# A change to a kernel

A Trainium2 kernel in raw Bass. Each change is traced through the code before it is run; then its result is given, and at the end why.

## The inputs

The reference program's inputs, by name, type and shape:

~~~text
L0_attn_x: float32 [16, 256, 128]
L0_attn_Wqkv: float32 [128, 3072]
L0_attn_Wout: float32 [1024, 128]
L0_attn_bout: float32 [128]
L0_ffn_ln1_w: float32 [128]
L0_ffn_ln2_w: float32 [128]
L0_ffn_wqkv: float32 [192, 128]
L0_ffn_wo: float32 [128, 128]
L0_ffn_gate_w: float32 [8, 128]
L0_ffn_w13: float32 [8, 512, 128]
L0_ffn_w2: float32 [8, 128, 256]
L1_attn_Wq: float32 [128, 1024]
L1_attn_Wk: float32 [128, 1024]
L1_attn_Wv: float32 [128, 1024]
L1_attn_Wg: float32 [128, 1024]
L1_attn_bg: float32 [1024]
L1_attn_Wo: float32 [1024, 128]
L1_attn_ln1_w: float32 [128]
L1_attn_ln1_b: float32 [128]
L1_attn_ln2_w: float32 [128]
L1_attn_ln2_b: float32 [128]
L1_attn_W1: float32 [128, 512]
L1_attn_b1: float32 [512]
L1_attn_W2: float32 [512, 128]
L1_attn_b2: float32 [128]
L1_ffn_Wg: float32 [128, 8]
L1_ffn_bg: float32 [8]
L1_ffn_W1: float32 [8, 128, 512]
L1_ffn_b1: float32 [8, 512]
L1_ffn_W2: float32 [8, 512, 128]
L1_ffn_b2: float32 [8, 128]
~~~

## The kernel

This version passes the check below. Parts that the changes do not touch are left out, as marked.

~~~python
from contextlib import ExitStack
import concourse.bass as bass
import numpy as np
from concourse import mybir
B, N, D = 16, 256, 128
P = 128
NT = N // P
H, DH = 16, 64
NP = H // 2
INNER = H * DH
NHF, NKV, HD = 16, 4, 8
GR = NHF // NKV
E = 8
# ... lines 14 to 18 left out
V0 = DH + 1
NEG = -3.0e38
HB = B // 2
CAP = HB * N
TPE = CAP // P
NTB, TB = 42, 6
NTD, TD, TF = 24, 3, 5
# ... lines 26 to 33 stand in the diff
def uses_in_order(stages):
    names = []
    def tile_step(u):
        count = tiles_in(stages)[0]
        if u < count:
            names.append(f"tx{u}")
        if count and 1 <= u <= count:
            names.append(f"th{u - 1}")
        if count and 2 <= u <= count + 1:
            names.append(f"ty{u - 2}")
    def first_z():
        if "P" in stages:
            names.append("zT")
        if "C" in stages:
            names.append("rank1")
# ... lines 49 to 127 left out
def psum_plan():
    plans, uses, nxt, total = [], [], 0, [0] * RING
    for stages, times in SEGMENTS:
# ... lines 131 to 137 left out
        plans.append(plan)
        uses.append(n)
# ... lines 140 to 142 left out
TILE_STEPS = (("tile", "loaded"), ("tile", "out"), ("tile", "stored"))
PER = {
    "H": {"act_chain": 2, "dve_chain": 6, "ln0_rstd": 1, "ln0_stat": 1, "rms0_rstd": 1, "rms0_stat": 1, "x_ready": 1, "xn_ready": 1,
# ... lines 146 to 151 stand in the diff
    "C": {"a_ready": 2, "act_chain": 6, "at3_ready": 2, "cd_ready": 1, "counted1": 1, "dve_chain": 18,
          "gelu_half": 2, "intra_done": 1, "kd_part": 3, "kd_ready": 1, "ks": 4,
          "ln2_rstd": 1, "ln2_stat": 1, "qd_part": 3, "qd_ready": 1, "qn_part": 3, "qn_ready": 1,
          "recC_ready": 1, "recC_stored": 1, "rk_ready": 1, "rq_ready": 4, "rows1_free": 1, "scattered1": 1, "slots1_ready": 1,
          "ssk_ready": 1, "z2_ready": 1},
    "D": {**{f"{name}{s}_{what}": 1 for s in range(TD) for name, what in TILE_STEPS}},
    "F": {"dve_chain": B, "out_ready": B, "sgE_ready": B, **{f"{name}{s}_{what}": len(range(s, NTD, TF)) for s in range(TF) for name, what in TILE_STEPS}},
# ... lines 159 to 161 left out
def build(nc, A, out, debug=None):
# ... lines 163 to 166 left out
    with ctx:
# ... lines 168 to 184 left out
        cols = sb("cols", [P, 48])
# ... lines 186 to 190 left out
        ident = sb("ident", [P, P])
# ... lines 192 to 212 left out
        big = sb("big", [P, 2 * INNER + NT * H * V0 + 2 * INNER])
# ... lines 214 to 230 left out
        tx = sb("tx", [P, TB, D])
        txT = sb("txT", [P, TB, P])
        tg = sb("tg", [P, TD * F1])
        ty = sb("ty", [P, TB, D])
        recA = sb("recA", [P, REC_A])
# ... lines 236 to 239 left out
        recC = sb("recC", [P, REC_C])
# ... lines 241 to 246 left out
        tab = sb("tab", [1, 4, 2 * NTB], dt.int32)
# ... lines 248 to 261 left out
        wB = [wt[:, s * WB:(s + 1) * WB] for s in range(TB)]
        wD = [wt[:, s * WD:(s + 1) * WD] for s in range(TD)]
# ... lines 264 to 281 left out
        v_tok = big[:, 2 * INNER:2 * INNER + NT * H * V0].rearrange("p (t h v) -> p t h v", t=NT, v=V0)
# ... lines 283 to 308 left out
        XR = [nc.dram_tensor(f"rows{h}", (ROWS, D), f32).ap() for h in range(2)]
        YR = [nc.dram_tensor(f"outs{h}", (ROWS, D), f32).ap() for h in range(2)]
        KA = nc.dram_tensor("keepA", (B, P, REC_A), f32).ap()
        KC = nc.dram_tensor("keepC", (B, P, REC_C), f32).ap()
        sems = {}
        def sem(name):
            if name not in sems:
                sems[name] = ctx.enter_context(nc.semaphore(name))
            return sems[name]
        for b in range(RING):
            sem(f"bank{b}_full"), sem(f"bank{b}_free")
        now = {}
        def segment(n, i):
            now.update(n=n, i=i, plan=PLANS[n], stages=SEGMENTS[n][0], count={})
        def rows_before(stage):
            return sum(times for stages, times in SEGMENTS[:now["n"]] if stage in stages)
        def row(stage):
            return now["i"] + rows_before(stage)
        def turns(stage):
            return HB - 1 if stage == "B" else HB
        def half(stage):
            return rows_before(stage) // turns(stage)
        def all_given(name, by=1, first=0):
            return sem(name), sum(times * in_body(stages, name) for stages, times in SEGMENTS[:now["n"] + 1]) * by + first
        def bank(use):
            return psum[:, now["plan"][use][0], :]
        def given(name, n=1, by=1):
            before = sum(times * in_body(stages, name) for stages, times in SEGMENTS[:now["n"]])
            return sem(name), now["i"] * (in_body(now["stages"], name) * by) + (before + n) * by
# ... lines 338 to 355 left out
        def checked():
            for name, n in now["count"].items():
                assert n == in_body(now["stages"], name), (now["stages"], name, n)
        def kd_b16(i):
            return reg[0:1, i * 512:(i + 1) * 512].bitcast(b16)
        blk = ctx.enter_context(nc.Block())
        NLOAD, NFIRST, ZEROS = [0], [0], 5
        @blk.sync
        def _(sp):
            def load_first(dst, src):
                NFIRST[0] += 1
                sp.dma_start(dst, src).then_inc(sem("first_weights"), 16)
# ... lines 368 to 377 stand in the diff
            load_first(wv9[:, :], A["wv9"])
            load_first(wout0, A["wout0"])
            load_first(boutb[:, :], A["bout"].partition_broadcast(P))
            load_first(identb[:, :], A["identb"])
            load_first(cmask[:, :, :], A["cmask"])
            load_first(woR, A["woR"])
            load_first(gateT[:, :], A["gateT"])
            load_first(iota8[:, :], A["iota8"])
            load_first(lowb[:, :], A["lowb"])
            load_first(onesb[:, :], A["onesb"])
            load_first(rconst[:, :], A["rconst"])
# ... lines 389 to 397 left out
            sp.wait_ge(sem("bg_split"), 1)
            for i in range(3):
                sp.dma_start(bg3[i:i + 1, :], kd_b16(i)).then_inc(sem("bg3_ready"), 16)
            sp.sem_inc(sem("stored"), 16)
            sp.wait_ge(sem("zeros"), ZEROS)
            for buffer in XR + YR:
                sp.dma_start(buffer[E * CAP:].rearrange("(p r) d -> p (r d)", p=P), zero_rows[:, 0:10 * D]).then_inc(sem("later_zeros"), 16)
            for s in range(TB):
# ... lines 406 to 429 stand in the diff
                sp.sem_inc(sem("zero_turn"), 1)
                for e in range(E):
                    part = XR[0][e * CAP:(e + 1) * CAP].rearrange("(n p r) d -> n p (r d)", n=HB, p=P)
                    sp.dma_start(part[g], zero_rows[:, 0:2 * D]).then_inc(sem("rows_zeroed"), 16)
                for buffer in (XR[1], YR[0], YR[1]):
                    part = buffer[0:E * CAP].rearrange("(n p r) d -> n p (r d)", n=HB, p=P)
                    sp.dma_start(part[g], zero_rows).then_inc(sem("later_zeros"), 16)
            def last_tiles():
                rows, outs, places = XR[1].rearrange("(j p) d -> j p d", p=P), YR[1].rearrange("(j p) d -> j p d", p=P), []
                def load(j):
                    s, n = j % TF, j // TF
                    sp.wait_ge(*given(f"tile{s}_out", n + 1))
                    where = sp.value_load(tab[0:1, 3, j:j + 1], min_val=0, max_val=ROWS // P - 1)
                    expert = sp.value_load(tab[0:1, 3, NTB + j:NTB + j + 1], min_val=0, max_val=E - 1)
                    places.append(where)
                    sp.dma_start(wF[s], A["wD"][expert]).then_inc(sem(f"tile{s}_loaded"), 16)
                    sp.dma_start(tx[:, s, :], rows[where]).then_inc(sem(f"tile{s}_loaded"), 16)
                def store(n):
                    sp.wait_ge(*given("out_ready", n + 1))
                    where = kept_C[n // HB][:, n % HB, 0:NT * D].rearrange("p (t d) -> p t d", t=NT)
                    sp.dma_start(out[n].rearrange("(t p) d -> p t d", p=P), where).then_inc(sem("stored"), 16)
                for j in range(TF):
                    load(j)
                sp.wait_ge(*all_given("recC_ready"))
                sp.dma_start(KC[B - 1], recC[:, :]).then_inc(sem("recC_stored"), 16)
                for s in range(TF):
                    sp.wait_ge(*given(f"tile{s}_stored", 1, 16))
                sp.wait_ge(*all_given("recC_stored", 16, 16))
                sp.sem_inc(sem("kept"), 1)
                for j in range(NTD):
                    s, n = j % TF, j // TF
                    sp.wait_ge(*given(f"tile{s}_out", n + 2))
                    sp.dma_start(outs[places[j]], ty[:, s, :]).then_inc(sem(f"tile{s}_stored"), 16)
                    if j + TF < NTD:
                        load(j + TF)
                    if j >= HB and j % 2 == 0:
                        store((j - HB) // 2)
                for s in range(TF):
                    sp.wait_ge(*all_given(f"tile{s}_stored", 16, 16))
                sp.sem_inc(sem("kept"), 1)
                for n in range(HB, B):
                    store(n)
            def body():
                stages = now["stages"]
                if "H" in stages and now["n"]:
                    sp.wait_ge(*given("x_free", 0))
# ... lines 476 to 485 stand in the diff
                if now["n"] == 5:
# ... lines 487 to 502 stand in the diff
                n = now["n"]
# ... lines 504 to 519 stand in the diff
                    body()
                else:
                    with sp.Fori(0, times) as i:
                        segment(n, i)
# ... lines 524 to 526 left out
            sp.wait_ge(sem("stored"), 16 * (B + 1))
        @blk.gpsimd
        def _(g):
            g.memset(kvb[:, :, :], 0.0).then_inc(sem("zeros"), 1)
            g.memset(v9[:, :, :, :], 0.0).then_inc(sem("zeros"), 1)
            g.memset(ones32[:, :], 1.0).then_inc(sem("zeros"), 1)
            g.memset(mneg[:, :, :], 0.0).then_inc(sem("zeros"), 1)
            g.memset(zero_rows, 0.0).then_inc(sem("zeros"), 1)
            g.sem_inc(sem("rows1_free"), 1)
            g.sem_inc(sem("h2_free"), 1)
            def scatter():
                rows = XR[half("G")]
                g.wait_ge(*given("slots_ready"))
                g.sem_inc(sem("pool_turn"), 1)
                if now["n"] == 2:
                    g.wait_ge(sem("rows_zeroed"), (now["i"] + 1) * 16 * E)
                    g.sem_inc(sem("pool_turn"), 1)
                for t in range(NT):
                    for k in range(2):
                        c = 2 * t + k
                        nc.gpsimd.indirect_dma_start(rows, bass.IndirectOffsetOnAxis(ap=slotsA[:, c:c + 1], axis=0), h2[:, t, :], None).then_inc(sem("scattered"), 16)
                g.wait_ge(*given("scattered", 1, 64))
                g.sem_inc(sem("h2_free"), 1)
            def first_rows():
# ... lines 551 to 553 left out
                g.sem_inc(sem("pool_turn"), 1)
                g.dma_start(inA[:, :], KA[row("P")]).then_inc(sem("inA_ready"), 16)
                g.dma_start(xC[:, :, :], A["x"][row("P")].rearrange("(t p) d -> p t d", p=P)).then_inc(sem("inA_ready"), 16)
                g.wait_ge(*given("inA_ready", 1, 32))
                g.sem_inc(sem("pool_turn"), 1)
                for t in range(NT):
                    for k in range(2):
                        c = 2 * t + k
                        nc.gpsimd.indirect_dma_start(yg[:, k, t, :], None, YR[half("P")], bass.IndirectOffsetOnAxis(ap=slots_in[:, c:c + 1], axis=0)).then_inc(sem("yg_ready"), 16)
            def attention1():
                g.wait_ge(*given("slots1_ready"))
                g.sem_inc(sem("pool_turn"), 1)
                for t in range(NT):
                    nc.gpsimd.indirect_dma_start(XR[half("C")], bass.IndirectOffsetOnAxis(ap=slotsC[:, t:t + 1], axis=0), xn1[:, t, :], None).then_inc(sem("scattered1"), 16)
                g.wait_ge(*given("scattered1", 1, 32))
                g.sem_inc(sem("rows1_free"), 1)
            def outputs():
                for h in range(2):
                    g.dma_start(kept_C[h], KC[h * HB:(h + 1) * HB].rearrange("n p f -> p n f")).then_inc(sem(f"kept{h}_in"), 16)
                for h in range(2):
                    g.wait_ge(sem(f"kept{h}_in"), 16)
                    if h:
                        g.wait_ge(sem("kept"), 4)
                    for n in range(HB):
                        slots_in = kept_C[h][:, n, 2 * NT * D:REC_C].bitcast(dt.uint32)
                        for t in range(NT):
                            nc.gpsimd.indirect_dma_start(mixed[h][:, n, t * D:(t + 1) * D], None, YR[h],
                                                         bass.IndirectOffsetOnAxis(ap=slots_in[:, t:t + 1], axis=0)).then_inc(sem(f"mixed{h}_in"), 16)
            def body():
                if now["stages"] == "GP":
                    first_rows()
                if "G" in now["stages"]:
# ... lines 586 to 588 left out
                if "C" in now["stages"]:
                    attention1()
                if "F" in now["stages"]:
                    outputs()
                checked()
            def ahead():
# ... lines 595 to 609 stand in the diff
                ahead()
                if times == 1:
                    segment(n, 0)
                    body()
# ... lines 614 to 620 left out
        def _(pe):
            mm = nc.tensor.matmul
            def tr(dst, src, idn=None):
                k = src.shape[0]
# ... lines 625 to 632 stand in the diff
                if not count:
                    return
                if u < count:
                    s = u % slots
                    pe.wait_ge(*given(f"tile{s}_loaded", u // slots + 1, 32))
                    pe.wait_ge(*emptied(f"tx{u}"))
                    tr(bank(f"tx{u}")[:, 0:P], tx[:, s, :]).then_inc(*fills(f"tx{u}"))
                if 1 <= u <= count:
                    j, s = u - 1, (u - 1) % slots
                    pe.wait_ge(*read_out(f"tx{j}"))
                    pe.wait_ge(*emptied(f"th{j}"))
                    view = wB if "B" in stages else wF if "F" in stages else wD
                    for c in range(4):
                        last = mm(bank(f"th{j}")[:, c * P:(c + 1) * P], view[s][:, c * P:(c + 1) * P], txT[:, s, :], start=True, stop=True)
                    last.then_inc(*fills(f"th{j}"))
                if 2 <= u <= count + 1:
                    j, s = u - 2, (u - 2) % slots
                    pe.wait_ge(*read_out(f"th{j}"))
                    pe.wait_ge(*emptied(f"ty{j}"))
# ... lines 652 to 655 left out
                    last.then_inc(*fills(f"ty{j}"))
# ... lines 657 to 709 left out
            def attention0():
# ... lines 711 to 748 left out
                def numerators(t):
                    if t == 0:
                        for j in range(4):
                            pe.wait_ge(*read_out(f"kv{j}"))
                        pe.sem_inc(sem("tiles_open"), 1)
# ... lines 754 to 766 left out
                def weighted(t):
                    pe.wait_ge(*emptied(f"pn{t}"))
                    pe.wait_ge(*emptied(f"pd{t}"))
                    pe.sem_inc(sem("tiles_open"), 1)
# ... lines 771 to 869 left out
            def attention1():
# ... lines 871 to 894 left out
                for t in range(NT):
                    for c in range(2):
                        pe.wait_ge(*emptied(f"tv{t}{c}"))
                        mm(bank(f"tv{t}{c}"), zT[:, t * P:(t + 1) * P], lqkvg[:, 2 * INNER + c * 512:2 * INNER + (c + 1) * 512], start=True, stop=True).then_inc(*fills(f"tv{t}{c}"))
# ... lines 899 to 905 left out
                for t in range(NT):
                    for c in range(2):
                        pe.wait_ge(*emptied(f"s{t}{c}"))
                    pe.sem_inc(sem("tiles_open"), 1)
# ... lines 910 to 926 left out
                for chunks in ((0, 1), (2,)):
                    for n in chunks:
                        pe.wait_ge(*emptied(f"st{n}"))
                    pe.sem_inc(sem("tiles_open"), 1)
# ... lines 931 to 940 left out
                for hh in range(2):
                    for ch in range(2):
                        pe.wait_ge(*emptied(f"o{ch}{hh}"))
                    pe.sem_inc(sem("tiles_open"), 1)
# ... lines 945 to 955 left out
                pe.sem_inc(sem("tiles_open"), 1)
# ... lines 957 to 999 left out
            def body():
# ... lines 1001 to 1004 left out
                else:
# ... lines 1006 to 1009 left out
                    for u in range(tiles_in(now["stages"])[0] + 2):
                        tile_step(u)
                        if "G" in now["stages"] and u == 1:
# ... lines 1013 to 1018 left out
                    first_qk("lk", INNER)
                if now["n"] == 5:
                    pe.wait_ge(sem("weights2"), 16 * 3)
                if now["n"] == 1:
# ... lines 1023 to 1028 stand in the diff
                else:
                    with pe.Fori(0, times) as i:
                        segment(n, i)
                        body()
        @blk.scalar
        def _(act):
            af = nc.scalar.activation
            def rstd(name, src, dst, scale, bias):
                act.wait_ge(*given(f"{name}_stat"))
# ... lines 1038 to 1044 stand in the diff
                af(dst, src, ACT.Exp, scale=-1.0).then_inc(*signals("act_chain"))
                act.wait_ge(*chained("act_chain"))
                af(dst, dst, ACT.Ln, bias=1.0).then_inc(*signals("act_chain"))
                act.wait_ge(*chained("act_chain"))
                af(dst, dst, ACT.Exp, scale=-1.0).then_inc(*signals(ready))
            def tile_step(u):
                stages = now["stages"]
                count, slots = tiles_in(stages)
                if not count:
                    return
                if u < count:
                    act.wait_ge(*filled(f"tx{u}"))
                    scale = cols[:, 1:2] if "B" in stages else 1.0
                    af(txT[:, u % slots, :], bank(f"tx{u}")[:, 0:P], ACT.Copy, scale=scale).then_inc(*frees(f"tx{u}"))
                if 1 <= u <= count:
# ... lines 1060 to 1083 left out
            def first_k():
# ... lines 1085 to 1090 left out
                act.sem_inc(*signals("kT_ready"))
# ... lines 1092 to 1112 left out
            def h2_turned():
# ... lines 1114 to 1116 left out
                af(hT[:, :], bank("hT")[:, 0:N], ACT.Copy, scale=cols[:, 1:2]).then_inc(*frees("hT"))
# ... lines 1118 to 1122 left out
            def attention0():
# ... lines 1124 to 1136 left out
                for t in range(NT):
                    for c in range(2):
                        act.wait_ge(*filled(f"v{t}{c}"))
                        af(v_tok[:, t, 8 * c:8 * c + 8, 0:DH], bank(f"v{t}{c}").rearrange("p (h d) -> p h d", d=DH), ACT.Copy).then_inc(*frees(f"v{t}{c}"))
# ... lines 1141 to 1173 left out
            def attention1():
# ... lines 1175 to 1193 left out
                for t in range(NT):
                    for c in range(2):
                        act.wait_ge(*filled(f"d{t}{c}"))
                        af(pbd[:, t, c, :, :], bank(f"d{t}{c}").rearrange("p (a n) -> p a n", a=NP), ACT.Exp, scale=-1.0 / DH).then_inc(*frees(f"d{t}{c}"))
# ... lines 1198 to 1233 left out
            def output(n):
                h, m = n // HB, n % HB
                act.wait_ge(sem(f"mixed{h}_in"), 16 * NT * HB)
                af(mixed[h][:, m, :], mixed[h][:, m, :], ACT.Silu).then_inc(*signals("sgE_ready"))
            def body():
# ... lines 1239 to 1242 left out
                else:
# ... lines 1244 to 1246 left out
                    for u in range(tiles_in(now["stages"])[0] + 2):
# ... lines 1248 to 1250 left out
                        if last and HB <= u < NTD and u % 2 == 0:
                            output((u - HB) // 2)
# ... lines 1253 to 1261 left out
                    if last:
                        for n in range(HB, B):
                            output(n)
                if now["n"] == 1:
# ... lines 1266 to 1272 stand in the diff
                    body()
                else:
                    with act.Fori(0, times) as i:
# ... lines 1276 to 1278 left out
        def _(dve):
# ... lines 1280 to 1292 left out
            def normed(dst, src, name, ready=None):
                stats(src, name)
                dve.wait_ge(*given(f"{name}_rstd"))
                for t in range(NT):
                    ins = v.tensor_scalar(dst[:, t, :], src[:, t, :], small[:, 2 * t:2 * t + 1], small[:, 4 + t:5 + t], ALU.subtract, ALU.mult)
                    if t == NT - 1 and ready:
                        ins.then_inc(*signals(ready))
                    else:
                        ins.then_inc(*signals("dve_chain"))
# ... lines 1302 to 1323 stand in the diff
            lg = small[:, 160:176].rearrange("p (t e) -> p t e", t=NT)
            m8 = small[:, 176:192].rearrange("p (t e) -> p t e", t=NT)
            idf = small[:, 192:208].rearrange("p (t e) -> p t e", t=NT)
            io = iota8[:, :].rearrange("p (o e) -> p o e", o=1).to_broadcast([P, NT, E])
            oh1 = small[:, 256:272].rearrange("p (t e) -> p t e", t=NT)
            def tile_step(u):
                stages = now["stages"]
                count, slots = tiles_in(stages)
                if not count:
                    return
                if 1 <= u <= count and "B" in stages:
# ... lines 1335 to 1340 left out
                if 2 <= u <= count + 1:
                    j, s = u - 2, (u - 2) % slots
                    dve.wait_ge(*filled(f"ty{j}"))
                    dve.wait_ge(*given(f"tile{s}_stored", j // slots + 1, 16))
                    if "B" in stages:
                        v.tensor_copy(ty[:, s, :], bank(f"ty{j}")[:, 0:D]).then_inc(*frees(f"ty{j}"))
                    else:
                        v.tensor_tensor(ty[:, s, :], bank(f"ty{j}")[:, 0:D], (wF if "F" in stages else wD)[s][:, 8 * P + 4:], ALU.add).then_inc(*frees(f"ty{j}"))
                    dve.wait_ge(*read_out(f"ty{j}"))
                    dve.sem_inc(*signals(f"tile{s}_out"))
# ... lines 1351 to 1363 left out
            def rows_given():
# ... lines 1365 to 1368 left out
                v.tensor_copy(slotsA, rt[:, 64:68]).then_inc(*signals("slots_ready"))
            def restart(carried):
                resets[0] += 1
                v.tensor_copy(cnt[:, carried, :], ebase).then_inc(sem("counts_reset"), 1)
                dve.wait_ge(sem("counts_reset"), resets[0])
            def table(carried, which):
                n = [0]
                def step(ins):
                    n[0] += 1
                    ins.then_inc(sem("table_chain"), 1)
                    tables[0] += 1
                    dve.wait_ge(sem("table_chain"), tables[0])
                count, tiles, ends = tabw[:, 2, 0:E], tabw[:, 2, E:2 * E], tabw[:, 2, 2 * E:3 * E]
# ... lines 1382 to 1401 left out
                v.tensor_copy(tab[:, which, NTB:2 * NTB], filled_no).then_inc(sem("table_ready"), 1)
            tables, resets = [0], [0]
            def first_sum():
# ... lines 1405 to 1407 left out
                for k in range(2):
                    for t in range(NT):
                        ins = v.scalar_tensor_tensor(out=acc[:, t, :], in0=yg[:, k, t, :], scalar=gw_in[:, 2 * t + k:2 * t + k + 1],
# ... lines 1411 to 1416 left out
            def first_x1():
# ... lines 1418 to 1428 left out
                dve.sem_inc(*signals("inA_free"))
# ... lines 1430 to 1451 left out
            def z_inputs():
# ... lines 1453 to 1456 left out
                v.tensor_scalar(xT[:, 1, :], bank("zT")[:, N:2 * N], cols[:, 2:3], cols[:, 40:41], ALU.mult, ALU.add).then_inc(*frees("zT"))
            def head_stats():
                if "H" not in now["stages"]:
                    return
                dve.wait_ge(*given("x_ready", 1, 16))
                stats(x, "ln0")
            def head_norm():
# ... lines 1464 to 1470 left out
                dve.sem_inc(*signals("x_free"))
# ... lines 1472 to 1539 left out
            def attention0():
# ... lines 1541 to 1548 left out
                def maxima_added(t):
                    dve.wait_ge(*filled(f"mT{t}"))
                    for r in range(GR):
                        ts = slice(t * P, (t + 1) * P)
                        ins = v.scalar_tensor_tensor(out=qr[:, r, ts], in0=bank(f"mT{t}")[:, 0:P], scalar=cols[:, 44 + r:45 + r], in1=qr[:, r, ts], op0=ALU.mult, op1=ALU.add)
# ... lines 1554 to 1556 left out
                def queries(pair):
                    for j in (2 * pair, 2 * pair + 1):
                        dve.wait_ge(*read_out(f"q{j}"))
                        s = slice(2 * j, 2 * j + 2)
                        ins = v.scalar_tensor_tensor(out=qt[:, s, :], in0=e_q[:, s, :], scalar=1.0, in1=qt[:, s, :], op0=ALU.min, op1=ALU.add)
                        ins.then_inc(*signals("q0_ready" if j == 3 else "q0_part"))
                def divided(t):
                    for pair in range(2):
# ... lines 1565 to 1573 left out
                        for j in (2 * pair, 2 * pair + 1):
# ... lines 1575 to 1577 left out
                            v.tensor_tensor(ot, nm[:, :, :, 0:DH], rb, ALU.mult).then_inc(*frees(f"num{t}{j}"))
                v.tensor_copy(xk[:, :, :], xn[:, :, :]).then_inc(*signals("dve_chain"))
                dve.wait_ge(*filled("rT"))
                v.tensor_scalar(xT[:, 1, :], bank("rT")[:, 0:N], cols[:, 0:1], None, ALU.mult).then_inc(*frees("rT"))
# ... lines 1582 to 1596 left out
                v.scalar_tensor_tensor(out=kr[:, :], in0=kr[:, :], scalar=cols[:, 43:44], in1=krs, op0=ALU.add, op1=ALU.add).then_inc(*signals("rope_ready"))
# ... lines 1598 to 1604 left out
                for t in range(NT):
                    for c in range(2):
                        dve.wait_ge(*read_out(f"k{t}{c}"))
                        s = slice(c * 512, (c + 1) * 512)
                        ins = v.scalar_tensor_tensor(out=k_tok[:, t, s], in0=e_k[:, t, s], scalar=1.0, in1=k_tok[:, t, s], op0=ALU.min, op1=ALU.add)
# ... lines 1610 to 1641 left out
                if "G" in now["stages"]:
                    dve.wait_ge(*given("recA_stored", 2, 16))
# ... lines 1644 to 1649 left out
                dve.sem_inc(*signals("x2_ready"))
                tile_step(7)
            def attention1():
# ... lines 1653 to 1657 left out
                for t in range(NT):
                    dve.wait_ge(*given("a_ready", t + 1))
                    am = small[:, 272 + t * H:272 + (t + 1) * H]
                    v.tensor_reduce(am, a_tok[:, t, :].rearrange("p (h d) -> p h d", d=DH), AX.X, ALU.add).then_inc(*signals("dve_chain"))
                    dve.wait_ge(*chained("dve_chain"))
                    v.tensor_tensor(at3[:, t, :, :], am.rearrange("p (h o) -> p h o", o=1).to_broadcast([P, H, CH]),
                                         tri64[:, :].rearrange("p (o c) -> p o c", o=1).to_broadcast([P, H, CH]), ALU.mult).then_inc(*signals("at3_ready"))
# ... lines 1665 to 1669 left out
                v.tensor_reduce(small[:, 96:128], ks_row.rearrange("p (h d) -> p h d", d=DH), AX.X, ALU.add).then_inc(*signals("dve_chain"))
# ... lines 1671 to 1674 left out
                for j in range(4):
                    dve.wait_ge(*given("rq_ready", j + 1))
                    s = slice(2 * j, 2 * j + 2)
                    ins = v.scalar_tensor_tensor(out=qt[:, s, :], in0=sqT[:, s, :], scalar=1e3, in1=qt[:, s, :], op0=ALU.mult, op1=ALU.mult)
                    ins.then_inc(*signals("qn_ready" if j == 3 else "qn_part"))
                first_sum()
                dve.wait_ge(*given("recC_stored", 1, 16))
# ... lines 1682 to 1691 left out
                for t in range(NT):
                    for c in range(2):
                        dve.wait_ge(*read_out(f"te{t}{c}"))
                        s = slice(c * 512, (c + 1) * 512)
                        ins = v.tensor_tensor(kd[:, t, s], kd[:, t, s], k_tok[:, t, s], ALU.mult)
# ... lines 1697 to 1710 left out
                for j in range(4):
                    s = slice(2 * j, 2 * j + 2)
                    ins = v.tensor_tensor(el[:, s, :], el[:, s, :], qt[:, s, :], ALU.mult)
                    ins.then_inc(*signals("qd_ready" if j == 3 else "qd_part"))
                for n in range(NC - 1):
# ... lines 1716 to 1719 left out
                    else:
                        v.tensor_tensor(st[:, n, :, :], st[:, n - 1, :, :], cd[:, :, n:n + 1].to_broadcast([P, NP, DH]), ALU.mult).then_inc(*signals("dve_chain"))
# ... lines 1722 to 1740 left out
                v.tensor_copy(chosen1[:, :, :], oh1).then_inc(*signals("counted1"))
                first_norm_b()
                tile_step(3)
# ... lines 1744 to 1753 stand in the diff
                dve.wait_ge(*read_out("wo1"))
                normed(xr1, y2, "ln2", "z2_ready")
                tile_step(4)
                dve.wait_ge(*filled("z2T"))
                v.tensor_scalar(xT[:, 0, :], bank("z2T")[:, 0:N], cols[:, 3:4], cols[:, 41:42], ALU.mult, ALU.add).then_inc(*frees("z2T"))
# ... lines 1759 to 1766 left out
                dve.sem_inc(*signals("recC_ready"))
# ... lines 1768 to 1776 left out
            def body():
# ... lines 1778 to 1781 left out
                else:
# ... lines 1783 to 1789 left out
                    for u in range(tiles_in(now["stages"])[0] + 2):
                        tile_step(u)
                        if last and HB <= u < NTD and u % 2 == 0:
                            output((u - HB) // 2)
# ... lines 1794 to 1800 left out
                    if last:
                        for n in range(HB, B):
                            output(n)
                if now["n"] == 1:
                    dve.wait_ge(sem("weights"), 16 * NLOAD[0])
                checked()
            def after():
# ... lines 1808 to 1816 stand in the diff
                else:
                    with dve.Fori(0, times) as i:
                        segment(n, i)
# ... lines 1820 to 1823 left out
def kernel(**inputs):
    import concourse.bacc as bacc
    from concourse.bass_utils import run_bass_kernel_spmd
    I = {k: np.asarray(v) for k, v in inputs.items()}
# ... lines 1828 to 1853 left out
    wD = np.concatenate([I["L1_ffn_W1"], I["L1_ffn_W2"].reshape(E, 4, P, D).transpose(0, 2, 1, 3).reshape(E, P, 4 * D),
                         I["L1_ffn_b1"].reshape(E, 4, P).transpose(0, 2, 1), np.repeat(I["L1_ffn_b2"][:, None, :], P, 1)], -1)
    wB = np.concatenate([I["L0_ffn_w13"].transpose(0, 2, 1), I["L0_ffn_w2"].reshape(E, D, 2, P).transpose(0, 3, 2, 1).reshape(E, P, 2 * D)], -1)
    rconst = np.concatenate([np.arange(E) * CAP, np.arange(TPE) * P, np.tril(np.ones((E, E))).reshape(-1), np.arange(NTB)]).astype(np.float32)
    shift = (np.arange(P)[:, None] % 32 == HD + np.arange(GR)[None, :]).astype(np.float32)
    cols = np.concatenate([
# ... lines 1860 to 1870 left out
    arrays = {
# ... lines 1872 to 1876 left out
        "mg": I["L1_ffn_Wg"], "cols": ca(cols), "bgm": I["L1_ffn_bg"], "b2": I["L1_attn_b2"], "wB": ca(wB), "wD": ca(wD), "rconst": np.tile(rconst, (P, 1)),
# ... lines 1878 to 1886 left out
    A = {n: nc.dram_tensor(f"in_{n}", a.shape, mybir.dt.from_np(a.dtype), kind="ExternalInput").ap() for n, a in arrays.items()}
# ... lines 1888 to 1891 left out
~~~

## The check

Each version is built for the chip and then run in the instruction-level simulator with its race detector on. The run must end, and the outputs must be finite and agree with the reference within bounds. A version can fail by a data race, a semaphore race, a deadlock, NaN or inf, wrong values, a read of memory that it has not written, or a refusal by the build. The simulator fills memory that was never written with NaN and refuses most reads of bytes that still belong to an earlier tile.

## Change 1, to the kernel above

~~~diff
--- before.py
+++ after.py
@@ -26,8 +26,8 @@
 ROWS = E * CAP + 10 * P
 WB, WD = 2 * F0 + 2 * D, 8 * P + 4 + D
 REC_A, REC_C = 2 * NT * D + 4 * NT, 2 * NT * D + NT
-SEGMENTS = [("H", 1), ("AH", 1), ("AHG", HB), ("AHGB", HB - 2), ("AGB", 1), ("GP", 1), ("CPB", HB - 1), ("CP", 1), ("CPD", HB - 1),
-            ("CD", 1), ("F", 1)]
+SEGMENTS = [("H", 1), ("AH", 1), ("AHG", HB), ("AHGBL", HB - 2), ("AGB", 1), ("GP", 1), ("CPBL", HB - 2), ("CPB", 1), ("CP", 1),
+            ("CPDL", HB - 1), ("CD", 1), ("F", 1)]
 RING = 8
 def tiles_in(stages):
     return (TB, TB) if "B" in stages else (TD, TD) if "D" in stages else (NTD, TF) if "F" in stages else (0, 1)
@@ -146,6 +146,7 @@
           "xnT_ready": 1, "xr_ready": 1, "x_free": 1},
     "A": {"dve_chain": 25, "ek": 4, "eq": 4, "k0_part": 3, "k0_ready": 1, "rden_ready": 2, "q0_part": 3, "q0_ready": 1, "rope_ready": 1, "x2_ready": 1},
     "G": {"act_chain": 3, "counted": 1, "dve_chain": 14, "eg_ready": 1, "h2_free": 1, "h2_ready": 1, "lg_ready": 1, "recA_stored": 1, "rms2_rstd": 1, "scattered": 1, "slots_ready": 1},
+    "L": {},
     "B": {"act_chain": 2 * TB, "dve_chain": TB, **{f"{name}{s}_{what}": 1 for s in range(TB) for name, what in TILE_STEPS}, **{f"tile{s}_gated": 1 for s in range(TB)}},
     "P": {"act_chain": 4, "dve_chain": 13, "ez_clamped": 2, "acc0_ready": 1, "inA_free": 1, "inA_ready": 1, "kT_ready": 1, "ln1_rstd": 1, "ln1_stat": 1,
           "ln1b_rstd": 1, "ln1b_stat": 1, "sg_ready": 1, "sq_done": 4, "yg_ready": 1, "z1_ready": 1, "x1_ready": 1},
@@ -368,10 +369,10 @@
             def load(dst, src):
                 NLOAD[0] += 1
                 sp.dma_start(dst, src).then_inc(sem("weights"), 16)
+            sp.dma_start(x[:, :, :], A["x"][0].rearrange("(t p) d -> p t d", p=P)).then_inc(sem("x_ready"), 16)
+            sp.dma_start(cols[:, :], A["cols"]).then_inc(sem("head_constants"), 16)
+            sp.dma_start(ident[:, :], A["ident"]).then_inc(sem("head_constants"), 16)
             sp.dma_start(big[0:1, 0:INNER], A["bg"]).then_inc(sem("bg_loaded"), 16)
-            sp.dma_start(x[:, :, :], A["x"][0].rearrange("(t p) d -> p t d", p=P)).then_inc(sem("x_ready"), 16)
-            load_first(cols[:, :], A["cols"])
-            load_first(ident[:, :], A["ident"])
             load_first(wqkv0, A["wqkv0"])
             load_first(wrope, A["wrope"])
             load_first(ropec, A["ropec"])
@@ -406,24 +407,41 @@
                 sp.sem_inc(sem(f"tile{s}_stored"), 16)
             sp.sem_inc(sem("recA_stored"), 16)
             sp.sem_inc(sem("recC_stored"), 16)
-            def tile_loads(stage, count, weights, view):
-                table, which = half(stage), half(stage) + (0 if stage == "B" else 2)
-                places = []
+            kinds = {"B": (TB, A["wB"], wB), "D": (TD, A["wD"], wD)}
+            def tile_load(stage, s, ahead):
+                count, weights, view = kinds[stage]
+                which = half(stage) + (0 if stage == "B" else 2)
+                j = now["i"] * count + (rows_before(stage) - half(stage) * turns(stage) + ahead) * count + s
+                where = sp.value_load(tab[0:1, which, bass.ds(j, 1)], min_val=0, max_val=ROWS // P - 1)
+                expert = sp.value_load(tab[0:1, which, bass.ds(j + NTB, 1)], min_val=0, max_val=E - 1)
+                sp.dma_start(view[s], weights[expert]).then_inc(sem(f"tile{s}_loaded"), 16)
+                sp.dma_start(tx[:, s, :], XR[half(stage)].rearrange("(j p) d -> j p d", p=P)[where]).then_inc(sem(f"tile{s}_loaded"), 16)
+            def first_loads(stage):
+                for s in range(kinds[stage][0]):
+                    sp.wait_ge(*all_given(f"tile{s}_out", 1, 1))
+                    sp.sem_inc(sem("tile_turn"), 1)
+                    count, weights, view = kinds[stage]
+                    group = rows_before(stage) // turns(stage)
+                    which = group + (0 if stage == "B" else 2)
+                    where = sp.value_load(tab[0:1, which, s:s + 1], min_val=0, max_val=ROWS // P - 1)
+                    expert = sp.value_load(tab[0:1, which, NTB + s:NTB + s + 1], min_val=0, max_val=E - 1)
+                    sp.dma_start(view[s], weights[expert]).then_inc(sem(f"tile{s}_loaded"), 16)
+                    sp.dma_start(tx[:, s, :], XR[group].rearrange("(j p) d -> j p d", p=P)[where]).then_inc(sem(f"tile{s}_loaded"), 16)
+            def tiles(stage, place, between):
+                count = kinds[stage][0]
+                which = half(stage) + (0 if stage == "B" else 2)
                 for s in range(count):
-                    sp.wait_ge(*given(f"tile{s}_out"))
+                    if s == place:
+                        between()
+                    sp.wait_ge(*given(f"tile{s}_out", 2))
                     sp.sem_inc(sem("tile_turn"), 1)
                     j = now["i"] * count + (rows_before(stage) - half(stage) * turns(stage)) * count + s
                     where = sp.value_load(tab[0:1, which, bass.ds(j, 1)], min_val=0, max_val=ROWS // P - 1)
-                    expert = sp.value_load(tab[0:1, which, bass.ds(j + NTB, 1)], min_val=0, max_val=E - 1)
-                    places.append(where)
-                    sp.dma_start(view[s], weights[expert]).then_inc(sem(f"tile{s}_loaded"), 16)
-                    sp.dma_start(tx[:, s, :], XR[table].rearrange("(j p) d -> j p d", p=P)[where]).then_inc(sem(f"tile{s}_loaded"), 16)
-                return places
-            def tile_stores(stage, count, places):
-                table = half(stage)
-                for s in range(count):
-                    sp.wait_ge(*given(f"tile{s}_out", 2))
-                    sp.dma_start(YR[table].rearrange("(j p) d -> j p d", p=P)[places[s]], ty[:, s, :]).then_inc(sem(f"tile{s}_stored"), 16)
+                    sp.dma_start(YR[half(stage)].rearrange("(j p) d -> j p d", p=P)[where], ty[:, s, :]).then_inc(sem(f"tile{s}_stored"), 16)
+                    if "L" in now["stages"]:
+                        tile_load(stage, s, 1)
+                if place >= count:
+                    between()
             def zero_fill():
                 g = row("G")
                 sp.wait_ge(*given("h2_free"))
@@ -476,10 +494,6 @@
                     sp.dma_start(x[:, :, :], A["x"][row("H")].rearrange("(t p) d -> p t d", p=P)).then_inc(sem("x_ready"), 16)
                 if now["n"] == 2:
                     zero_fill()
-                if "B" in stages:
-                    places = tile_loads("B", TB, A["wB"], wB)
-                if "D" in stages:
-                    places = tile_loads("D", TD, A["wD"], wD)
                 if now["n"] == 4:
                     sp.wait_ge(*read_out("v11"))
                     sp.dma_start(lqkvg, A["lqkvg"]).then_inc(sem("weights1"), 16)
@@ -487,16 +501,21 @@
                     sp.wait_ge(*given("h2_ready"))
                     for dst, name in ((lwo, "lwo"), (lw1, "lw1"), (lw2, "lw2")):
                         sp.dma_start(dst, A[name]).then_inc(sem("weights2"), 16)
-                if "G" in stages:
-                    sp.wait_ge(*given("slots_ready"))
-                    sp.dma_start(KA[row("G")], recA[:, :]).then_inc(sem("recA_stored"), 16)
+                def record_A():
+                    if "G" in stages:
+                        sp.wait_ge(*given("slots_ready"))
+                        sp.dma_start(KA[row("G")], recA[:, :]).then_inc(sem("recA_stored"), 16)
+                def record_C():
+                    if "C" in stages and "P" in stages:
+                        sp.wait_ge(*given("recC_ready"))
+                        sp.dma_start(KC[row("C")], recC[:, :]).then_inc(sem("recC_stored"), 16)
+                record, place = (record_C, 4) if "C" in stages else (record_A, 2)
                 if "B" in stages:
-                    tile_stores("B", TB, places)
-                if "D" in stages:
-                    tile_stores("D", TD, places)
-                if "C" in stages and "P" in stages:
-                    sp.wait_ge(*given("recC_ready"))
-                    sp.dma_start(KC[row("C")], recC[:, :]).then_inc(sem("recC_stored"), 16)
+                    tiles("B", place, record)
+                elif "D" in stages:
+                    tiles("D", place, record)
+                else:
+                    record()
                 if "F" in stages:
                     last_tiles()
             def after():
@@ -504,16 +523,18 @@
                 if n == 2:
                     sp.wait_ge(sem("later_zeros"), 16 * (4 + 3 * HB))
                     sp.sem_inc(sem("zeroed"), 1)
-                if n in (4, 6):
+                if n in (4, 7):
                     for s in range(TB):
                         sp.wait_ge(*all_given(f"tile{s}_stored", 16, 16))
                     sp.wait_ge(*all_given("recA_stored", 16, 16))
                     sp.wait_ge(*all_given("recC_stored", 16, 16))
                     sp.sem_inc(sem("kept"), 1)
-                if n in (2, 5, 7, 9):
-                    k = (2, 5, 7, 9).index(n) + 1
+                if n in (2, 5, 8, 10):
+                    k = (2, 5, 8, 10).index(n) + 1
                     sp.wait_ge(sem("table_ready"), k)
                     sp.wait_ge(sem("rows_ready"), k)
+                if n in (2, 5, 8):
+                    first_loads("D" if n == 8 else "B")
             for n, (stages, times) in enumerate(SEGMENTS):
                 if times == 1:
                     segment(n, 0)
@@ -595,15 +616,15 @@
                 n = now["n"]
                 if n == 3:
                     g.wait_ge(sem("zeroed"), 1)
-                if n in (5, 7, 10):
-                    g.wait_ge(sem("kept"), (5, 7, 10).index(n) + 1)
+                if n in (5, 8, 11):
+                    g.wait_ge(sem("kept"), (5, 8, 11).index(n) + 1)
             def after():
                 n = now["n"]
                 if n in (2, 5):
                     g.wait_ge(*all_given("scattered", 64))
-                if n in (7, 9):
+                if n in (8, 10):
                     g.wait_ge(*all_given("scattered1", 32))
-                if n in (2, 5, 7, 9):
+                if n in (2, 5, 8, 10):
                     g.sem_inc(sem("rows_ready"), 1)
             for n, (stages, times) in enumerate(SEGMENTS):
                 segment(n, 0)
@@ -625,8 +646,7 @@
                 return nc.tensor.transpose(dst, src, ident[0:k, 0:k])
             for b in range(RING):
                 pe.sem_inc(sem(f"bank{b}_free"), 1)
-            pe.wait_ge(sem("first_weights"), 16 * NFIRST[0])
-            pe.wait_ge(sem("zeros"), ZEROS)
+            pe.wait_ge(sem("head_constants"), 32)
             def tile_step(u):
                 stages = now["stages"]
                 count, slots = tiles_in(stages)
@@ -1023,6 +1043,9 @@
                     pe.wait_ge(sem("weights"), 16 * NLOAD[0])
                     pe.wait_ge(sem("bg3_ready"), 48)
             for n, (stages, times) in enumerate(SEGMENTS):
+                if n == 1:
+                    pe.wait_ge(sem("first_weights"), 16 * NFIRST[0])
+                    pe.wait_ge(sem("zeros"), ZEROS)
                 if times == 1:
                     segment(n, 0)
                     body()
@@ -1038,7 +1061,7 @@
                 af(dst, src, ACT.Ln, scale=scale, bias=bias).then_inc(*signals("act_chain"))
                 act.wait_ge(*chained("act_chain"))
                 af(dst, dst, ACT.Exp, scale=-0.5).then_inc(*signals(f"{name}_rstd"))
-            act.wait_ge(sem("first_weights"), 16 * NFIRST[0])
+            act.wait_ge(sem("head_constants"), 32)
             act.preload_act_table_set("natural_log_exp_and_others")
             eps = cols[:, 42:43]
             def logistic(dst, src, ready):
@@ -1266,7 +1289,10 @@
                     act.wait_ge(sem("weights"), 16 * NLOAD[0])
                 checked()
             for n, (stages, times) in enumerate(SEGMENTS):
-                if n == 10:
+                if n == 1:
+                    act.wait_ge(sem("first_weights"), 16 * NFIRST[0])
+                    act.wait_ge(sem("bg3_ready"), 16)
+                if n == 11:
                     act.preload_act_table_set("silu_and_others")
                 if times == 1:
                     segment(n, 0)
@@ -1302,22 +1328,7 @@
                         dve.wait_ge(*chained("dve_chain"))
             def tok(ap):
                 return ap.rearrange("p (t d) -> p t d", t=NT)
-            dve.wait_ge(sem("bg_loaded"), 16)
-            ch0 = [0]
-            def step(ins):
-                ch0[0] += 1
-                ins.then_inc(sem("setup_chain"), 1)
-                dve.wait_ge(sem("setup_chain"), ch0[0])
-            bg_whole, rest = big[0:1, 0:INNER], big[0:1, INNER:2 * INNER]
-            step(v.tensor_copy(kd_b16(0), bg_whole))
-            step(v.tensor_tensor(rest, bg_whole, kd_b16(0), ALU.subtract))
-            step(v.tensor_copy(kd_b16(1), rest))
-            step(v.tensor_tensor(rest, rest, kd_b16(1), ALU.subtract))
-            v.tensor_copy(kd_b16(2), rest).then_inc(sem("bg_split"), 1)
-            dve.wait_ge(sem("bg3_ready"), 48)
-            dve.wait_ge(sem("first_weights"), 16 * NFIRST[0])
-            dve.wait_ge(sem("zeros"), ZEROS)
-            v.memset(v_tok[:, :, :, DH:V0], 1.0).then_inc(sem("ones_ready"), 1)
+            dve.wait_ge(sem("head_constants"), 32)
             for s in range(TB):
                 dve.sem_inc(sem(f"tile{s}_out"), 1)
             dve.sem_inc(sem("inA_free"), 1)
@@ -1744,10 +1755,10 @@
                 z_inputs()
                 slots(ranked1, "rank1", 1, picked1, [slotf1], [oh1], "slots1_ready")
                 v.tensor_copy(slotsC, slotf1).then_inc(*signals("slots1_ready"))
-                if now["n"] == 7:
+                if now["n"] == 8:
                     table(1, 2)
                     restart(1)
-                if now["n"] == 9:
+                if now["n"] == 10:
                     table(1, 3)
                 dve.wait_ge(*filled("wo1"))
                 v.tensor_tensor(y2[:, :, :], xn1[:, :, :], tok(bank("wo1")[:, 0:N]), ALU.add).then_inc(*frees("wo1"))
@@ -1808,9 +1819,28 @@
                 if now["n"] == 2:
                     table(0, 0)
                     restart(0)
-            restart(0)
-            restart(1)
+            def first_constants():
+                dve.wait_ge(sem("bg_loaded"), 16)
+                ch0 = [0]
+                def step(ins):
+                    ch0[0] += 1
+                    ins.then_inc(sem("setup_chain"), 1)
+                    dve.wait_ge(sem("setup_chain"), ch0[0])
+                bg_whole, rest = big[0:1, 0:INNER], big[0:1, INNER:2 * INNER]
+                step(v.tensor_copy(kd_b16(0), bg_whole))
+                step(v.tensor_tensor(rest, bg_whole, kd_b16(0), ALU.subtract))
+                step(v.tensor_copy(kd_b16(1), rest))
+                step(v.tensor_tensor(rest, rest, kd_b16(1), ALU.subtract))
+                v.tensor_copy(kd_b16(2), rest).then_inc(sem("bg_split"), 1)
+                dve.wait_ge(sem("bg3_ready"), 48)
+                dve.wait_ge(sem("first_weights"), 16 * NFIRST[0])
+                dve.wait_ge(sem("zeros"), ZEROS)
+                v.memset(v_tok[:, :, :, DH:V0], 1.0).then_inc(sem("ones_ready"), 1)
+                restart(0)
+                restart(1)
             for n, (stages, times) in enumerate(SEGMENTS):
+                if n == 1:
+                    first_constants()
                 if times == 1:
                     segment(n, 0)
                     body()
~~~

### Trace

1. The hunks, in order.
 - SEGMENTS goes from 11 to 12 entries: 0 H, 1 AH, 2 AHG x8, 3 AHGBL x6, 4 AGB, 5 GP, 6 CPBL x6, 7 CPB, 8 CP, 9 CPDL x7, 10 CD, 11 F.
 - PER gains "L": {}.
 - Sync prologue: `x`, `cols` and `ident` load first, the last two on new semaphore `head_constants`. `bg` follows.
 - `tile_loads`/`tile_stores` become `tile_load`, `first_loads`, `tiles`. They touch tx, ty, wt views, tab, XR, YR, tile{s}_out/_loaded/_stored.
 - Sync body: `record_A`/`record_C` run at place 2 or 4 among the tiles.
 - Sync `after`: indices are shifted and `first_loads` is added at n 2, 5, 8.
 - Pool: indices are shifted.
 - PE, ACT, DVE start on `head_constants`. PE takes `first_weights` and `zeros` at n 1, and ACT takes `first_weights` and `bg3_ready` 16 at n 1.
 - DVE: the bias split, ones and restarts move into `first_constants` at n 1. Table indices go 7 to 8 and 9 to 10.

2. Do the segment counts hold? B runs 6+1 bodies, then 6+1, so `turns("B")` = 7 fits. D runs 7+1 = 8. C runs 6+1+1 = 8, then 7+1 = 8. P runs 1+6+1 = 8 before segment 8, so `half("P")` is 1 there with row 8. `half("C")` is 7//8 = 0 in segment 8 and 1 in segment 9. The new indices 8, 10, 11 name the same roles as the old 7, 9, 10. Uses of `now["n"]` or of whole stage strings in left-out lines cannot be tested.

3. Tile table indices. Segment 3, i=0: the store reads j = s and the load ahead reads 6+s. At i=5 they are 30+s and 36+s. Segment 4 stores (6-0)*6+s = 36+s, the last being 41 of 42. Segment 6, i=0: rows_before("B") = 7, half 1, store s, load 6+s. Segment 7: (13-7)*6+s = 36+s. D: segment 9 at i=6 loads 21+s, the last being 23. Segment 10 stores 21+s. All are in range.

4. Load counts against PE's `given(f"tile{s}_loaded", ..., 32)`. `first_loads` at n=2 waits `all_given(tile{s}_out, 1, 1)` = 1, which DVE's opening `sem_inc` gives. It then gives 32. Six L bodies give six more pairs, 7*32 in all, and segments 3 and 4 use seven. At n=5 the wait is 7+1 = 8, and seven pairs follow. At n=8 it is 15, then 1+7 pairs for D. `all_given` uses no loop index, so calling it after a Fori is sound.

5. Does a load ahead overwrite live bytes? `tiles` waits `given(f"tile{s}_out", 2)`, which in segment 3 at i=0 is 2. DVE gives it after `read_out(f"ty{j}")`, which lies behind PE's reads of tx[s] and the weights. The D operand read `wD[s][:, 8 * P + 4:]` belongs to that same DVE instruction. That is the value the old next-body wait had. wD[0] reaches across more than one wB slot, but `first_loads("D")` follows `table_ready` 3, which DVE raises in segment 8, behind every B tile. This closes.

6. DRAM. The first B loads follow `rows_ready` 1, given after `all_given("scattered", 64)`. D reads XR[0] after `rows_ready` 3, when `scattered1` for rows 0 to 7 is complete. Segment 9 scatters to XR[1], which B last read in segment 7. P reads YR[0] in 5 to 7 behind `kept` 1, and YR[1] from segment 8 behind `kept` 2, given after n=7. Stores of D to YR[0] come later.

7. Could the record placement deadlock? `record_A` waits `slots_ready` after the stores of tiles 0 and 1, whose outs are DVE steps 2 and 3. DVE waits `given("recA_stored", 2, 16)` near the end of attention0, before `tile_step(7)`. Steps 2 and 3 should be behind it, though their exact lines are left out. `record_C` at place 4 needs `recC_ready`. DVE waits only `given("recC_stored", 1, 16)`, the previous body's store, so no cycle shows. For D, 4 >= 3 puts the record last, as before.

8. Startup cycle? Sync reaches `sp.wait_ge(sem("bg_split"), 1)` and stops until DVE has run segment 0 and the split. Segment 0 on DVE needs x (16 on `x_ready`), `head_constants` 32, ACT's rstd and PE's transpose of xn, all given before that wait. The next `x` load is not needed until segment 1. No cycle is visible. `NFIRST` drops by the two moved loads, and the waits take it after sync is traced. `head_constants` has exactly two DMAs and is waited at 32, the full total.

9. Next, `zeros`. ACT no longer gets it through DVE's old prologue. In segment 1 ACT's evacuations such as `filled(f"v{t}{c}")` follow PE, which now waits `ZEROS` at n=1. This is ordered for those lines.

10. `bg3_ready`. Sync writes:
 `for i in range(3): sp.dma_start(bg3[i:i + 1, :], kd_b16(i)).then_inc(sem("bg3_ready"), 16)`
 with no wait between the three. DVE and PE wait 48. ACT's added line is `act.wait_ge(sem("bg3_ready"), 16)`. Which increments meet 16? The three copies are in flight together and the total is 48. The Trainium skill's DMA page states that completion is not FIFO per issuing engine, and that with two DMAs in flight on one semaphore a partial wait can be filled by the other's engine completions. So 16 may come from copy 0, from copy 1, from copy 2, or from a mixture.

11. Does anything close that? The purpose could be only "the split of big is over", since every increment lies behind `bg_split`. Functionally any of the three proves that. But the semaphore rule concerns which increment meets the wait, and three unordered ones can. ACT's other new wait, `first_weights`, orders nothing on `bg3_ready`. DVE's 48 in `first_constants` does not stand before ACT's wait.

12. Is memory also exposed? The copies read `reg[0:1, ...]`. After 16, all three of them may still be reading. Whether ACT writes reg early in segment 1, before a DVE signal, lies in left-out lines. Data damage is only possible. The ambiguous wait is in print and is met on every schedule.

13. Are the other partial waits in the code alike? `rows_zeroed` at (i+1)*128 has its next group gated by `h2_free`. `inA_ready` 32, `scattered` 64 and `tile{s}_loaded` 32 each take the whole group, with the next gated. Only ACT's 16 splits an open group.

14. Weighing. The pipelined tile loads, indices, tables and stage counts hold. The first fault expected is ACT's wait for 16 at segment 1, on a semaphore that three unordered DMAs raise. A data race in `reg` ranks second, as merely possible, and a hang over `recA_stored` third. The forecast is a semaphore race.

Verdict before the run: it fails with a semaphore race (chance of passing: 23 in 100).

### Result

The version failed with a semaphore race.

~~~text
SemaphoreRace: Activation (I-7560) waits for semaphore $122 bg3_ready >= 16, which can be met by SP (I-80) (incremented it to 16) and also by SP (I-82) (incremented it to 48): on hardware the wait may pass after either.
~~~

## Trying a fix

Steps 10 and 11 found this fault. Activation I-7560 is the added wait `bg3_ready` >= 16; SP I-80 and I-82 are, by their totals of 16 and 48, the first and last copies into `bg3`. Only the full 48 names a fixed set of increments.

~~~diff
--- before.py
+++ after.py
@@ -1292,5 +1292,5 @@
                 if n == 1:
                     act.wait_ge(sem("first_weights"), 16 * NFIRST[0])
-                    act.wait_ge(sem("bg3_ready"), 16)
+                    act.wait_ge(sem("bg3_ready"), 48)
                 if n == 11:
                     act.preload_act_table_set("silu_and_others")
~~~

At 48 all three increments are counted and no other printed line raises `bg3_ready`, so the wait is unambiguous and the copies have finished reading `reg`. No cycle appears: the copies need `bg_split`, which the vector engine gives at the opening of segment 1, after a segment 0 that the scalar engine has already served. What remains is a fault in left-out lines, such as an early scalar write over a constant or a segment number that was not shifted. Chance of passing: 84 in 100.

The patched version passed the check.

The run confirms that 48 ends the race and that no other fault in this version fails the check; the patched version was not run on a chip. The patch cures the fault, since ACT now counts every increment of `bg3_ready`. It gives up the overlap of ACT's segment 1 with the copies still in flight after 16. Whether ACT needs this wait at all rests on left-out lines and was not tested.

## Why change 1 failed

The rule is that a wait for a count must not be one that different, unordered increments can meet. It comes from the message, and the Trainium skill's DMA page agrees: copies in flight on one semaphore can fill a partial count between them. Before the change no printed line of ACT waited on `bg3_ready`; the printed waits, on PE and in the DVE prologue, took the full 48.

On a chip the early pass is real. Every increment lies behind `bg_split`, so 16 does prove that the split is over, but all three copies may still be reading `reg` or writing `bg3`. Whether ACT touches those bytes early in segment 1 stands in left-out lines, so actual damage is not settled and not run.

The trace in hindsight. Step 10 decided it, and step 11 rightly found nothing that closes the wait. Step 13 holds in the printed code where it says "Only ACT's 16 splits an open group": `pe.wait_ge(sem("weights2"), 16 * 3)`, for example, takes the whole group, since the printed loop issues exactly three copies. Step 6 slips in saying that B last read XR[1] in segment 7: that segment has no L, so `tiles` loads nothing there, and the last load from XR[1] is issued in the last body of segment 6. That is earlier, so the ordering it argues for stands. Steps 2, 7, 9 and 12 rested partly on left-out lines. The patched version keeps the tile loads, indices, record placement and startup order of steps 2 to 9, so the check found no fault there; the hang ranked third is absent. The possible race in `reg` from step 12 is removed by 48 as far as these copies go.

To carry over. When a change adds a wait for a count, check that every increment it does not count is ordered after the wait or after the increments it counts. Where several DMAs in flight share the semaphore with no such order, the wait has to take the full sum of their increments, even if only an event before all of them is wanted.
